# A change to a kernel

A Trainium2 kernel in raw Bass. Each change is traced through the code before it is run; then its result is given, and at the end why.

## The inputs

From the reference program:

~~~python
kernel_name = 'mk_macaron_d1_jaxref_r4_074989'
_drawn_inputs = setup_inputs
def setup_inputs(seed: int=0):
    np.random.seed(seed)
    _w = jnp.asarray
    def _L0_attn_setup():
        import jax, jax.numpy as jnp
        import numpy as np
        B, S, D, H = (4, 512, 256, 16)
        DH = D // H
        key = jax.random.key(seed)
        ks = jax.random.split(key, 9)
        sc = 0.02
        return {'x': jax.random.normal(ks[0], (B, S, D), jnp.float32), 'WQ': jax.random.normal(ks[1], (D, D), jnp.float32) * sc, 'bQ': jax.random.normal(ks[2], (D,), jnp.float32) * sc, 'WK': jax.random.normal(ks[3], (D, D), jnp.float32) * sc, 'bK': jax.random.normal(ks[4], (D,), jnp.float32) * sc, 'WV': jax.random.normal(ks[5], (D, D), jnp.float32) * sc, 'bV': jax.random.normal(ks[6], (D,), jnp.float32) * sc, 'WO': jax.random.normal(ks[7], (DH, D), jnp.float32) * sc, 'bO': jax.random.normal(ks[8], (D,), jnp.float32) * sc}
    _L0_attn_in = _L0_attn_setup()
    def _L0_ffn_setup():
        import jax, jax.numpy as jnp
        import numpy as np
        N_EXPERTS = 16
        TOP_K = 4
        HIDDEN = 256
        INTER = 128
        B, S = (2, 256)
        key = jax.random.key(seed)
        k1, k2, k3, k4, k5 = jax.random.split(key, 5)
        return {'hidden_states': jax.random.normal(k1, (B, S, HIDDEN), dtype=jnp.float32), 'gate_w': jax.random.normal(k2, (N_EXPERTS, HIDDEN), dtype=jnp.float32) * 0.02, 'w1': jax.random.normal(k3, (N_EXPERTS, HIDDEN, INTER), dtype=jnp.float32) * 0.02, 'w3': jax.random.normal(k4, (N_EXPERTS, HIDDEN, INTER), dtype=jnp.float32) * 0.02, 'w2': jax.random.normal(k5, (N_EXPERTS, INTER, HIDDEN), dtype=jnp.float32) * 0.02}
    _L0_ffn_in = _L0_ffn_setup()
    _d = {'L0_attn_x': _L0_attn_in['x'], 'L0_attn_WQ': _L0_attn_in['WQ'], 'L0_attn_bQ': _L0_attn_in['bQ'], 'L0_attn_WK': _L0_attn_in['WK'], 'L0_attn_bK': _L0_attn_in['bK'], 'L0_attn_WV': _L0_attn_in['WV'], 'L0_attn_bV': _L0_attn_in['bV'], 'L0_attn_WO': _L0_attn_in['WO'], 'L0_attn_bO': _L0_attn_in['bO'], 'L0_ffn_gate_w': _L0_ffn_in['gate_w'], 'L0_ffn_w1': _L0_ffn_in['w1'], 'L0_ffn_w3': _L0_ffn_in['w3'], 'L0_ffn_w2': _L0_ffn_in['w2']}
    _x0 = _d['L0_attn_x']
    _d['L0_attn_x'] = jax.random.normal(jax.random.fold_in(jax.random.key(seed), 1), (4, 1024, 256), dtype=_x0.dtype)
    del _x0
    return _d
def setup_inputs(seed=0):
    import zlib
    import numpy as np
    out = dict(_drawn_inputs(seed))
    spreads = {}
    factors = {'L0_attn_WQ': 8.0,
     'L0_attn_bQ': 8.0,
     'L0_attn_WK': 8.0,
     'L0_attn_bK': 8.0,
     'L0_attn_WV': 6.879,
     'L0_attn_bV': 8.0,
     'L0_attn_WO': 5.379,
     'L0_ffn_gate_w': 8.0,
     'L0_ffn_w1': 8.0,
     'L0_ffn_w3': 8.0,
     'L0_ffn_w2': 8.0}
    for name, (base, spread) in spreads.items():
        noise = np.random.default_rng([zlib.crc32(name.encode()), seed]).standard_normal(out[name].shape)
        drawn = base * np.exp(spread * noise) if base else spread * noise
        out[name] = jnp.asarray(drawn.astype(out[name].dtype))
    for name, factor in factors.items():
        out[name] = (out[name] * factor).astype(out[name].dtype)
    return out
~~~

## The kernel

This version passes the check below. Parts that the changes do not touch are left out, as marked.

~~~python
from contextlib import ExitStack
import concourse.bass as bass
from concourse import mybir
F32 = mybir.dt.float32
F32R = mybir.dt.float32r
BF16 = mybir.dt.bfloat16
ALU = mybir.AluOpType
ACT = mybir.ActivationFunctionType
AX = mybir.AxisListType
P = 128
B, S, D = 4, 1024, 256
TOKENS = B * S
# ... lines 13 to 21 left out
H, DH = 16, 16
QUAD = 4
QUADS = H // QUAD
QT = S // P
HALF = 512
# ... lines 27 to 29 left out
Q_PART = [0, 0, 1, 0, 2, 1]
K_PART = [0, 1, 0, 2, 0, 1]
SROWS = DH * len(Q_PART)
MROWS = 2
class Steps:
    def __init__(self, eng, sem):
        self.eng, self.sem, self.n, self.base = eng, sem, 0, 0
    def then(self, ins, alone=False):
        ins.then_inc(self.sem, 1)
        self.n += 1
        self.eng.wait_ge(self.sem, self.base + self.n)
        if alone:
            self.eng.sem_inc(self.sem, 1)
            self.n += 1
class Norm:
    def __init__(self, nc, ctx, name):
        def sb(n, shape, dt):
            return ctx.enter_context(nc.sbuf_tensor(f"{name}_{n}", shape, dt))
        def sem(n):
            return ctx.enter_context(nc.semaphore(f"{name}_{n}"))
# ... lines 50 to 68 left out
    def vector_stats(self, dve, steps, x_res, c):
        for j in range(CHUNK_TILES):
            ins = dve.bn_stats(self.stats[:, j, :], x_res[:, bass.ds(c * CHUNK_TILES + j, 1), :])
        steps.then(ins, alone=True)
# ... lines 73 to 75 left out
        dve.tensor_scalar(self.veps[:, :], self.mv[:, :, 1], EPS, None, ALU.add).then_inc(self.veps_ready, 1)
# ... lines 77 to 82 left out
    def vector_apply(self, dve, steps, x_res, c, k):
# ... lines 84 to 89 left out
        for j in range(CHUNK_TILES):
            dve.tensor_scalar(self.xn[:, j, :].rearrange("p (a d) -> p a d", a=1),
                              x_res[:, bass.ds(c * CHUNK_TILES + j, 1), :],
                              self.mv[:, j, 0:1], self.rstd[:, j:j + 1],
                              ALU.subtract, ALU.mult).then_inc(self.xn_ready, 1)
# ... lines 95 to 100 left out
    def scalar_start(self, act):
        act.sem_inc(self.xt_ready, 2)
    def scalar_copy(self, act, j, k):
        act.wait_ge(self.turned_ready, k * CHUNK_TILES + j + 1)
        act.activation(self.xt[:, :, j * P:(j + 1) * P],
                       self.turned[:, j % 2, 0:KT * P].rearrange("p (h t) -> p h t", h=KT),
                       ACT.Copy).then_inc(self.xt_ready, 1)
    def scalar_hi(self, act, k, par):
        act.wait_ge(self.xt_ready, (k + 1) * CHUNK_TILES + 2)
        act.activation(self.xt_hi[:, bass.ds(par, 1), :, :], self.xt[:, :, :].rearrange("p (a h) t -> p a h t", a=1),
                       ACT.Copy).then_inc(self.hi_ready, 1)
# ... lines 112 to 119 left out
def ffn(nc, name, x_in, x_res, ident, gate_w, w1, w3, w2, out):
    with ExitStack() as ctx:
        def sb(n, shape, dt):
            return ctx.enter_context(nc.sbuf_tensor(f"{name}_{n}", shape, dt))
        def ps(n, shape):
            return ctx.enter_context(nc.psum_tensor(f"{name}_{n}", shape, F32))
        def sem(n):
            return ctx.enter_context(nc.semaphore(f"{name}_{n}"))
# ... lines 128 to 152 left out
        o_ps = ps("o_ps", [P, 2, HALF])
# ... lines 154 to 160 left out
        steps_sem = sem("steps")
# ... lines 162 to 179 left out
        def _(sp):
            def load_weights(g):
                if g >= 2:
                    sp.wait_ge(w_lo_ready, g - 1)
# ... lines 184 to 189 left out
                sp.dma_start(w_stage[:, g % 2, :, 2 * n:], w2[es].rearrange("e p d -> p e d")).then_inc(w_loaded[g % 2], 16)
            sp.dma_start(gate_rows[:, :], gate_w).then_inc(gate_loaded, 16)
            if x_in is not None:
                x_view = x_in.rearrange("b (c j p) d -> (b c) p j d", p=P, j=CHUNK_TILES)
                sp.dma_start(x_res[:, 0:CHUNK_TILES, :], x_view[0]).then_inc(x_loaded[0], 16)
            load_weights(0)
            load_weights(1)
            if x_in is not None:
                for c in range(1, CHUNKS):
                    sp.dma_start(x_res[:, c * CHUNK_TILES:(c + 1) * CHUNK_TILES, :], x_view[c]).then_inc(x_loaded[c], 16)
            for g in range(2, E // WGROUP):
                load_weights(g)
            if out is not None:
                out_view = out.rearrange("b (c j p) d -> (b c) p j d", p=P, j=CHUNK_TILES)
                for c in range(CHUNKS):
                    sp.wait_ge(o_free[0], E * (c + 1) + 1)
                    sp.wait_ge(o_free[1], E * (c + 1) + 1)
                    sp.dma_start(out_view[c], x_res[:, c * CHUNK_TILES:(c + 1) * CHUNK_TILES, :]).then_inc(stored, 16)
                sp.wait_ge(stored, 16 * CHUNKS)
        @block.gpsimd
        def _(pool):
# ... lines 211 to 219 left out
        def _(act):
            norm.scalar_start(act)
            act.sem_inc(g_free, 2)
            def prepare(k, par, e):
# ... lines 224 to 227 left out
                if e == 8:
                    act.wait_ge(logit_turned, k + 1)
                    act.activation(logit_t[:, :], norm.turned[:, 0, 0:P], ACT.Copy).then_inc(logit_copied, 1)
            def expert(n, par):
# ... lines 232 to 236 left out
                act.activation(act_hi[:, par, :], act_f[:, par, :], ACT.Copy).then_inc(act_hi_ready, 1)
            def cut_weights(g):
                act.wait_ge(w_loaded[g % 2], 16 * w_dmas * (g // 2 + 1))
                act.activation(w_hi[:, g * WGROUP:(g + 1) * WGROUP, :], w_stage[:, g % 2, :, :],
                               ACT.Copy).then_inc(w_hi_ready, 1)
# ... lines 242 to 257 left out
        def _(dve):
            steps = Steps(dve, steps_sem)
            dve.sem_inc(u_free, 2)
            dve.sem_inc(o_free[0], 1)
            dve.sem_inc(o_free[1], 1)
            dve.memset(ones[:, :], 1.0)
            steps.then(dve.memset(gate_t[:, :, :], 0.0))
            def router(k, par, part):
                if part == 0:
# ... lines 267 to 271 left out
                    dve.sem_inc(logit_taken, 1)
# ... lines 273 to 309 left out
            def add_half(n, c, par, e, half):
                dve.wait_ge(o_ready[half], n + 3)
                dve.wait_ge(o_free[half], n + 1)
                for j in (2 * half, 2 * half + 1):
                    xs = x_res[:, bass.ds(c * CHUNK_TILES + j, 1), :]
                    ins = dve.scalar_tensor_tensor(
# ... lines 316 to 318 left out
                ins.then_inc(o_free[half], 1)
            def expert(n, par, before):
                dve.wait_ge(g_free, n + 3)
                dve.wait_ge(u_ready, n + 1)
                dve.tensor_tensor(act_f[:, par, :], u_ps[:, par, :], silu[:, par, :], ALU.mult).then_inc(u_free, 1)
# ... lines 324 to 360 left out
            at = steps.n
            chunk(0, True, True)
            per = steps.n - at
            with dve.Fori(1, CHUNKS - 1) as c:
                at = steps.n
# ... lines 366 to 370 left out
            for half in range(2):
                add_half(n - 1, CHUNKS - 1, (CHUNKS - 1) % 2, E - 1, half)
        @block.tensor
        def _(pe):
            pe.sem_inc(o_ready[0], 2)
            pe.sem_inc(o_ready[1], 2)
            pe.wait_ge(gate_loaded, 16)
            for h in range(KT):
                ins = pe.transpose(norm.turned[:, 0, h * E:(h + 1) * E], gate_rows[:, h * P:(h + 1) * P], ident[0:E, 0:E])
            ins.then_inc(gate_turned, 1)
            pe.wait_ge(gate_ready, 1)
            def prepare(k, e):
                if 2 <= e < 2 + CHUNK_TILES:
                    norm.tensor_turn(pe, ident, e - 2, k)
# ... lines 385 to 391 left out
                if e == 9:
                    pe.wait_ge(logit_copied, k + 1)
                    pe.transpose(norm.turned[:, 1, 0:P], logit_t[:, :], ident[:, :]).then_inc(logit_ready, 1)
            def up(n, par, xpar, e, c):
# ... lines 396 to 399 left out
                for i, (dst, free, ready) in enumerate(((g_ps, g_free, g_ready), (u_ps, u_free, u_ready))):
                    pe.wait_ge(free, n + 1)
                    for h in range(KT):
                        ws = slice((i * KT + h) * INTER, (i * KT + h + 1) * INTER)
                        xs = [t[:, bass.ds(xpar, 1), h, :].rearrange("p a t -> p (a t)") for t in (norm.xt_hi, norm.xt_lo)]
                        ins = three_passes(pe, dst[:, par, :], w_hi[:, e, ws], w_lo[:, e, ws],
                                           xs[0], xs[1], h == 0, h == KT - 1)
                    ins.then_inc(ready, 1)
            def down(n, par, e):
                pe.wait_ge(act_hi_ready, n + 1)
                pe.wait_ge(act_lo_ready, n + 1)
                for half in range(2):
                    pe.wait_ge(o_free[half], n + 1)
                    for j in (2 * half, 2 * half + 1):
                        ts = slice(j * P, (j + 1) * P)
                        ins = three_passes(pe, o_ps[:, half, (j % 2) * D:(j % 2 + 1) * D],
                                           act_hi[:, par, ts], act_lo[:, par, ts],
                                           w_hi[:, e, 2 * KT * INTER:], w_lo[:, e, 2 * KT * INTER:], True, True)
                    ins.then_inc(o_ready[half], 1)
            for e in range(E):
                prepare(0, e)
            def chunk(c, first, prep):
                for e in range(E):
                    n = c * E + e
                    up(n, e % 2, c % 2, e, c)
                    if e or not first:
# ... lines 426 to 429 left out
            with pe.Fori(1, CHUNKS - 1) as c:
# ... lines 431 to 433 left out
def project(nc, x_res, v_res, ident, weights, biases, parts):
    with ExitStack() as ctx:
        def sb(n, shape, dt):
            return ctx.enter_context(nc.sbuf_tensor(f"proj_{n}", shape, dt))
        def sem(n):
            return ctx.enter_context(nc.semaphore(f"proj_{n}"))
# ... lines 440 to 448 left out
        qk_ps = ctx.enter_context(nc.psum_tensor("proj_qk_ps", [P, 4, HALF], F32))
        v_ps = ctx.enter_context(nc.psum_tensor("proj_v_ps", [P, 2, HALF], F32))
# ... lines 451 to 453 left out
        steps_sem = sem("steps")
# ... lines 455 to 466 left out
        def _(sp):
            for i, w in enumerate(weights):
                sp.dma_start(w_stage[:, i, :, :], w.rearrange("(k p) n -> p k n", p=P)).then_inc(loaded, 16)
            with nc.allow_non_contiguous_dma(reason="two columns of biases"):
                for i in range(2):
                    sp.dma_start(bias_cols[:, i, :], biases[i].rearrange("(k p) -> p k", p=P)).then_inc(loaded, 16)
            for i in range(2):
                sp.dma_start(bias_v[:, i, :], biases[2].rearrange("(a d) -> a d", a=1).broadcast_to([P, D])).then_inc(loaded, 16)
            def store(c):
                for i in range(4):
                    sp.wait_ge(third_ready, c * 4 + i + 3)
                    sp.dma_start(parts[i // 2, :, (i % 2) * P:(i % 2 + 1) * P, bass.ds(c * CHUNK, CHUNK)]
                                 .rearrange("r p t -> p r t"), cut[:, i, :, :]).then_inc(stored[i], 16)
            with sp.Fori(0, CHUNKS) as c:
                store(c)
            for i in range(4):
                sp.wait_ge(stored[i], 16 * (CHUNKS + 1))
        @block.scalar
        def _(act):
            norm.scalar_start(act)
            for s in stored:
                act.sem_inc(s, 16)
            act.sem_inc(whole_ready, 2)
            act.sem_inc(first_ready, 4)
            def second(n, i):
                act.wait_ge(rest_ready, n + 1)
                act.activation(cut[:, i, 1, :], rest[:, i % 2, :], ACT.Copy).then_inc(second_ready, 1)
            def take(c):
                for i in range(4):
                    n = c * 4 + i
                    act.wait_ge(qk_ready, n + 1)
                    if i >= 2:
                        act.wait_ge(rest_ready, n - 1)
                    act.activation(whole[:, i % 2, :], qk_ps[:, i, :], ACT.Identity,
                                   bias=bias_cols[:, i // 2, i % 2:i % 2 + 1]).then_inc(whole_ready, 1)
                    act.wait_ge(stored[i], 16 * (c + 1))
                    act.activation(cut[:, i, 0, :], qk_ps[:, i, :], ACT.Identity,
                                   bias=bias_cols[:, i // 2, i % 2:i % 2 + 1]).then_inc(first_ready, 1)
                    if i >= 2:
                        second(n - 2, i - 2)
# ... lines 507 to 512 left out
            act.activation(w_hi[:, :, :, :], w_stage[:, :, :, :], ACT.Copy).then_inc(w_hi_ready, 1)
            with act.Fori(0, CHUNKS - 1) as c:
                take(c)
# ... lines 516 to 518 left out
            take(CHUNKS - 1)
# ... lines 520 to 522 left out
        def _(pool):
            norm.pool_start(pool)
            norm.pool_root(pool, 0)
            def take(c):
                for i in range(4):
                    n = c * 4 + i
                    pool.wait_ge(whole_ready, n + 3)
                    pool.wait_ge(first_ready, n + 5)
                    pool.wait_ge(third_ready, n + 1)
                    pool.tensor_tensor(rest[:, i % 2, :], whole[:, i % 2, :], cut[:, i, 0, :],
                                       ALU.subtract).then_inc(rest_ready, 1)
            with pool.Fori(0, CHUNKS - 1) as c:
                norm.pool_root(pool, c + 1)
                take(c)
            take(CHUNKS - 1)
        @block.vector
        def _(dve):
            steps = Steps(dve, steps_sem)
            dve.sem_inc(v_free, 2)
            dve.memset(v_res[:, :, :, DH:DH + 1], 1.0)
# ... lines 543 to 549 left out
            def take_values(c, v):
                dve.wait_ge(v_ready, c * 2 + v + 1)
                dve.tensor_tensor(v_res[:, bass.ds(c * CHUNK_TILES + 2 * v, 2), :, 0:DH],
                                  v_ps[:, v, :].rearrange("p (j h d) -> p j h d", j=2, h=H),
                                  bias_v[:, :, :].rearrange("p j (h d) -> p j h d", h=H),
                                  ALU.add).then_inc(v_free, 1)
            dve.sem_inc(third_ready, 2)
            prepare_x(0)
            per = steps.n
# ... lines 559 to 564 left out
            with dve.Fori(0, CHUNKS - 1) as c:
                steps.base = c * per
# ... lines 567 to 574 left out
                assert steps.n == 2 * per
# ... lines 576 to 580 left out
        def _(pe):
            def turn(k):
                for j in range(CHUNK_TILES):
                    norm.tensor_turn(pe, ident, j, k)
# ... lines 585 to 596 left out
            def values(c, par):
# ... lines 598 to 605 left out
                    ins.then_inc(v_ready, 1)
            turn(0)
            pe.wait_ge(w_hi_ready, 1)
            pe.wait_ge(w_lo_ready, 1)
            with pe.Fori(0, CHUNKS // 2 - 1) as pair:
                for par in range(2):
                    c = pair * 2 + par
                    project_chunk(c)
                    turn(c + 1)
                    values(c, par)
            project_chunk(CHUNKS - 2)
            turn(CHUNKS - 1)
            values(CHUNKS - 2, 0)
            project_chunk(CHUNKS - 1)
            values(CHUNKS - 1, 1)
def attention(nc, x_res, v_res, ident, ident_b, mask_qk, mask_kq, wo, bo, parts):
    with ExitStack() as ctx:
        def sb(n, shape, dt):
            return ctx.enter_context(nc.sbuf_tensor(f"attn_{n}", shape, dt))
        def ps(n, shape):
            return ctx.enter_context(nc.psum_tensor(f"attn_{n}", shape, F32))
        def sem(n):
            return ctx.enter_context(nc.semaphore(f"attn_{n}"))
# ... lines 629 to 643 stand in the diff
        a_ps = ps("a_ps", [P, 2, HALF])
        b_ps = ps("b_ps", [P, 2, S])
        o_ps = ps("o_ps", [P, S])
        wo_zeroed = sem("wo_zeroed")
# ... lines 648 to 666 stand in the diff
        AHEAD = 20
# ... lines 668 to 680 stand in the diff
            def take(self):
                bank, number = (self.odd + self.n) % 2, self.base + self.n
                self.n += 1
# ... lines 684 to 689 stand in the diff
        @block.sync
        def _(sp):
            def load(b, q):
                for rows, i, order in ((k_rows, 1, K_PART), (q_rows, 0, Q_PART)):
                    for g, part in enumerate(order):
                        src = parts[i, part, q * QUAD * DH:(q + 1) * QUAD * DH, bass.ds(b * S, S)]
                        sp.dma_start(rows[q][g * DH:(g + 1) * DH, :, :],
                                     src.rearrange("(h d) t -> d h t", d=DH)).then_inc(qk_loaded[q], 16)
            def load_max(u, q):
                sp.wait_ge(max_cut, u + 1)
                for r in range(MROWS):
# ... lines 701 to 711 stand in the diff
                for q in range(QUADS):
# ... lines 713 to 761 stand in the diff
        @block.vector
        def _(dve):
            steps = Steps(dve, steps_sem)
# ... lines 765 to 781 stand in the diff
            def join_maxima(q):
                dve.wait_ge(a_free, ring.base + ring.n + 2)
                dve.tensor_tensor(max_a[:, q % 2, :, QT // 2:], max_a[:, q % 2, :, QT // 2:], max_b[:, :, :],
                                  ALU.max).then_inc(max_ready, 1)
            def cut_maxima():
                bank, number = ring.take()
                dve.wait_ge(a_ready, number + 1)
                ins = dve.tensor_scalar(neg_max[:, :], a_ps[0:QUAD * QT, bank, 0:P], -1.0, None, ALU.mult)
                ins.then_inc(a_free, 1)
# ... lines 791 to 817 stand in the diff
                    ins = dve.tensor_copy(z_t[:, i, :], a_ps[:, bank, 0:P])
# ... lines 819 to 824 stand in the diff
                    xs = x_res[:, bass.ds(b * QT + 2 * i, 2), :]
                    dve.tensor_tensor(xs, xs, a_ps[:, bank, :].rearrange("p (j d) -> p j d", j=2),
                                      ALU.add).then_inc(a_free, 1)
            for item in maxima:
                query_maxima(item, 0)
            join_maxima(0)
            for i, item in enumerate(maxima[:early]):
# ... lines 832 to 839 stand in the diff
                        query_maxima(maxima[early + n], q + 1)
                elif more2:
                    query_maxima(maxima[n - AHEAD], q + 2)
                if more and n == AHEAD - 1:
# ... lines 844 to 862 stand in the diff
                assert steps.n - at == per, (steps.n - at, per)
            steps.base = (B - 2) * per
            sequence(B - 1, True)
        @block.tensor
# ... lines 867 to 930 stand in the diff
                    pe.wait_ge(z_ready, b + 1)
# ... lines 932 to 986 stand in the diff
def constants(nc, ident, ident_b, mask_qk, mask_kq):
    with ExitStack() as ctx:
        filled = ctx.enter_context(nc.semaphore("filled"))
        made = ctx.enter_context(nc.semaphore("made"))
        block = ctx.enter_context(nc.Block())
        @block.gpsimd
        def _(pool):
            for t in (ident, ident_b, mask_qk, mask_kq):
                ins = pool.memset(t[:, :], 0.0)
                ins.then_inc(filled, 1)
            pool.wait_ge(filled, 4)
            for t in (ident, ident_b):
                pool.affine_select(out=t[:, :], in_=t[:, :], compare_op=ALU.not_equal, fill=1.0, base=0,
                                   pattern=[[-1, P]], channel_multiplier=1).then_inc(made, 1)
            pool.affine_select(out=mask_qk[:, :], in_=mask_qk[:, :], compare_op=ALU.is_ge, fill=NEG, base=0,
                               pattern=[[-1, P]], channel_multiplier=1).then_inc(made, 1)
            pool.affine_select(out=mask_kq[:, :], in_=mask_kq[:, :], compare_op=ALU.is_ge, fill=NEG, base=0,
                               pattern=[[1, P]], channel_multiplier=-1).then_inc(made, 1)
            pool.wait_ge(made, 4)
def program(nc, x, wq, bq, wk, bk, wv, bv, wo, bo, gate_w, w1, w3, w2, out):
    with ExitStack() as ctx:
        def sb(n, shape, dt):
            return ctx.enter_context(nc.sbuf_tensor(n, shape, dt))
        x_res = sb("x_res", [P, TILES, D], F32)
        ident = sb("ident", [P, P], F32)
        ident_b = sb("ident_b", [P, P], BF16)
        mask_qk = sb("mask_qk", [P, P], BF16)
        mask_kq = sb("mask_kq", [P, P], BF16)
        constants(nc, ident, ident_b, mask_qk, mask_kq)
        ffn(nc, "ffn1", x, x_res, ident, gate_w, w1, w3, w2, None)
        parts = nc.dram_tensor("qk_parts", [2, 3, D, TOKENS], BF16, kind="Internal").ap()
        with nc.sbuf_tensor("v_res", [P, TILES, H, DH + 1], F32) as v_res:
            project(nc, x_res, v_res, ident, (wq, wk, wv), (bq, bk, bv), parts)
            attention(nc, x_res, v_res, ident, ident_b, mask_qk, mask_kq, wo, bo, parts)
        ffn(nc, "ffn2", None, x_res, ident, gate_w, w1, w3, w2, out)
_INS = ["L0_attn_x", "L0_attn_WQ", "L0_attn_bQ", "L0_attn_WK", "L0_attn_bK", "L0_attn_WV", "L0_attn_bV",
        "L0_attn_WO", "L0_attn_bO", "L0_ffn_gate_w", "L0_ffn_w1", "L0_ffn_w3", "L0_ffn_w2"]
def kernel(**inputs):
# ... lines 1025 to 1034 left out
    args.append(nc.dram_tensor("out_0_dram", (B, S, D), F32, kind="ExternalOutput").ap())
# ... lines 1036 to 1038 left out
~~~

## The check

Each version is built for the chip and then run in the instruction-level simulator with its race detector on. The run must end, and the outputs must be finite and agree with the reference within bounds. A version can fail by a data race, a semaphore race, a deadlock, NaN or inf, wrong values, a read of memory that it has not written, or a refusal by the build. The simulator fills memory that was never written with NaN and refuses most reads of bytes that still belong to an earlier tile.

## Change 1, to the kernel above

~~~diff
--- before.py
+++ after.py
@@ -629,15 +629,16 @@
         q_rows = [sb(f"q_rows{q}", [P, QUAD, S], BF16) for q in range(QUADS)]
         k_rows = [sb(f"k_rows{q}", [P, QUAD, S], BF16) for q in range(QUADS)]
         v_now = sb("v_now", [P, QUADS, QT, QUAD * (DH + 1)], F32)
-        prob = sb("prob", [P, 2, QUAD, S], F32)
+        prob = [sb(f"prob{i}", [P, QUAD, S - i * P], F32) for i in range(3)]
         max_a = sb("max_a", [P, 2, QUAD, QT], F32)
         max_b = sb("max_b", [P, QUAD, QT // 2], F32)
         neg_max = sb("neg_max", [QUAD * QT, P], F32)
         max_parts = sb("max_parts", [QUAD * QT, MROWS, P], BF16)
         o_sb = sb("o_sb", [P, S], F32)
-        inv = sb("inv", [P, QT // 2, QUAD], F32)
-        weighted = sb("weighted", [P, QT // 2, QUAD, DH], F32)
-        summed = sb("summed", [P, QT // 2, DH], F32)
+        values = sb("values", [P, QT, QUAD, DH + 1], F32)
+        inv = sb("inv", [P, QT, QUAD, 1], F32)
+        weighted = sb("weighted", [P, QT, QUAD, DH], F32)
+        pairs = sb("pairs", [P, QT, 2, DH], F32)
         z = sb("z", [P, QT, 32], F32)
         z_t = sb("z_t", [P, 2, P], F32)
         wo_block = sb("wo_block", [P, QT // 2, D], F32)
@@ -648,19 +649,23 @@
         wo_loaded = sem("wo_loaded")
         qk_loaded = [sem(f"qk_loaded{q}") for q in range(QUADS)]
         ones_ready = sem("ones_ready")
+        o_zeroed = sem("o_zeroed")
         a_ready = sem("a_ready")
         a_free = sem("a_free")
         b_ready = sem("b_ready")
-        p_ready = sem("p_ready")
+        b_free = sem("b_free")
         v_copied = sem("v_copied")
         pv_ready = sem("pv_ready")
         o_copied = sem("o_copied")
+        inv_ready = sem("inv_ready")
+        values_taken = sem("values_taken")
         max_ready = sem("max_ready")
         max_cut = sem("max_cut")
         max_loaded = sem("max_loaded")
         z_ready = sem("z_ready")
         z_turned = sem("z_turned")
         steps_sem = sem("steps")
+        pool_steps_sem = sem("pool_steps")
         block = ctx.enter_context(nc.Block())
         scored = [(kt, h) for kt in range(QT) for h in range(QUAD)]
         steps_n = len(scored)
@@ -668,13 +673,17 @@
         maxima = [(h, QT - 1 - kt) for kt, h in scored]
         maxima = maxima[AHEAD:] + maxima[:AHEAD]
         early = steps_n - AHEAD
+        LEAD = 12
+        COPY_AT, TURN_AT, INVERT_AT, OUTPUT_AT = 2, 5, 6, 10
         a_chunks = QUAD * (QT + QT // 2)
         a_early = sum(1 + (qt >= QT // 2) for _, qt in maxima[:early])
-        a_start = sum(1 + (qt >= QT // 2) for _, qt in maxima[early:early + QUAD])
+        a_start = sum(1 + (qt >= QT // 2) for _, qt in maxima[early:early + LEAD])
         a_first = a_chunks + a_early + 1 + a_start
-        a_unit = a_chunks + 1 + 2
+        a_unit = a_chunks + 1
         a_seq = QUADS * a_unit + 2 + QT // 2
         assert a_seq % 2 == 0
+        b_unit = steps_n + 1
+        assert b_unit * QUADS % 2 == 0
         class Ring:
             def __init__(self):
                 self.base, self.n, self.odd = 0, 0, 0
@@ -684,6 +693,12 @@
                 return bank, number
             def sequence(self, b):
                 self.base, self.n, self.odd = a_first + b * a_seq, 0, a_first % 2
+        def b_place(b, q, n, first=False):
+            at = q * b_unit + n - 1 + (n > TURN_AT) + (first and n <= TURN_AT)
+            return at % 2, b * QUADS * b_unit + at
+        def b_place_values(b, q, more):
+            at = (q + 1) * b_unit + (TURN_AT if more else -1)
+            return at % 2, b * QUADS * b_unit + at
         def halves(qt):
             keys = (qt + 1) * P
             return [(f, min(HALF, keys - f), f + HALF >= keys) for f in range(0, keys, HALF)]
@@ -701,11 +716,12 @@
                     sp.dma_start(q_rows[q][SROWS + r:SROWS + r + 1, :, :].rearrange("p h (t c) -> p (h t) c", c=P),
                                  max_parts[:, r, :]).then_inc(max_loaded, 16)
             load(0, 0)
+            load(0, 1)
             sp.wait_ge(wo_zeroed, 1)
             for j in range(QT // 2):
                 sp.dma_start(wo_block[32 * j:32 * j + DH, j, :], wo).then_inc(wo_loaded, 16)
                 sp.dma_start(wo_block[32 * j + DH:32 * j + DH + 1, j, :], bo.rearrange("(a d) -> a d", a=1)).then_inc(wo_loaded, 16)
-            for q in range(1, QUADS):
+            for q in range(2, QUADS):
                 load(0, q)
             load_max(0, 0)
             def sequence(b, last):
@@ -713,49 +729,96 @@
                     if not last or q < QUADS - 1:
                         load_max(b * QUADS + q + 1, (q + 1) % QUADS)
                     if not last:
-                        sp.wait_ge(b_ready, (b * QUADS + q + 1) * steps_n)
+                        sp.wait_ge(b_ready, b_place(b, q, steps_n - 1)[1] + 1)
                         load(b + 1, q)
             with sp.Fori(0, B - 1) as b:
                 sequence(b, False)
             sequence(B - 1, True)
         @block.gpsimd
         def _(pool):
+            steps = Steps(pool, pool_steps_sem)
+            pool.sem_inc(z_turned, 1)
+            pool.sem_inc(values_taken, 1)
+            for q in range(QUADS):
+                ins = pool.memset(k_rows[q][SROWS:SROWS + MROWS, :, :], 1.0)
+            ins.then_inc(ones_ready, 1)
+            pool.wait_ge(ones_ready, 1)
             def copy(b, q):
                 pool.tensor_copy(v_now[:, q, :, :],
                                  v_res[:, bass.ds(b * QT, QT), q * QUAD:(q + 1) * QUAD, :]
                                  .rearrange("p t h d -> p t (h d)")).then_inc(v_copied, 1)
+            def head_sum(b, q):
+                pool.wait_ge(inv_ready, b * QUADS + q + 1)
+                ins = pool.tensor_tensor(weighted[:, :, :, :], values[:, :, :, 0:DH],
+                                         inv[:, :, :, :].broadcast_to([P, QT, QUAD, DH]), ALU.mult)
+                ins.then_inc(values_taken, 1)
+                pool.wait_ge(values_taken, b * QUADS + q + 2)
+                steps.then(pool.tensor_tensor(pairs[:, :, :, :], weighted[:, :, 0:2, :], weighted[:, :, 2:4, :], ALU.add))
+                if q == 0:
+                    pool.wait_ge(z_turned, b + 1)
+                    steps.then(pool.tensor_tensor(z[:, :, 0:DH], pairs[:, :, 0, :], pairs[:, :, 1, :], ALU.add))
+                    return
+                steps.then(pool.tensor_tensor(z[:, :, 0:DH], z[:, :, 0:DH], pairs[:, :, 0, :], ALU.add))
+                ins = pool.tensor_tensor(z[:, :, 0:DH], z[:, :, 0:DH], pairs[:, :, 1, :], ALU.add)
+                if q < QUADS - 1:
+                    steps.then(ins)
+                else:
+                    ins.then_inc(z_ready, 1)
             for q in range(QUADS):
                 copy(0, q)
-            with pool.Fori(1, B) as b:
+            steps.then(pool.memset(z[:, :, :], 0.0))
+            steps.then(pool.memset(z[:, :, DH:DH + 1], float(H)))
+            def sequence(b, last):
                 for q in range(QUADS):
-                    pool.wait_ge(pv_ready, ((b - 1) * QUADS + q + 1) * QT + 2)
-                    copy(b, q)
+                    if not last:
+                        pool.wait_ge(pv_ready, (b * QUADS + q + 1) * QT + 2)
+                        copy(b + 1, q)
+                    head_sum(b, q)
+            at = steps.n
+            per = 2 + 3 * (QUADS - 2) + 2
+            with pool.Fori(0, B - 1) as b:
+                steps.base = b * per
+                sequence(b, False)
+                assert steps.n - at == per, (steps.n - at, per)
+            steps.base = (B - 2) * per
+            sequence(B - 1, True)
         @block.scalar
         def _(act):
-            act.sem_inc(p_ready, 2)
+            act.sem_inc(b_free, 2)
             act.sem_inc(o_copied, 1)
-            def exponentials(u, n):
+            def exponentials(b, q, n, first=False):
                 kt, h = scored[n]
-                act.wait_ge(b_ready, u * steps_n + n + 1)
-                act.wait_ge(pv_ready, u * QT + kt + 1)
-                act.activation(prob[:, kt % 2, h, kt * P:], b_ps[:, n % 2, kt * P:], ACT.Exp,
-                               scale=float(DH) ** -0.5).then_inc(p_ready, 1)
+                b, q = b + q // QUADS, q % QUADS
+                slot, number = b_place(b, q, n, first)
+                act.wait_ge(b_ready, number + 1)
+                if h == 0 and kt != 2:
+                    act.wait_ge(pv_ready, (b * QUADS + q) * QT + (kt if kt > 2 else kt + 1))
+                at = (kt - kt % 3) * P
+                act.activation(prob[kt % 3][:, h, at:], b_ps[:, slot, kt * P:], ACT.Exp,
+                               scale=float(DH) ** -0.5).then_inc(b_free, 1)
+            def finish(b, q, n, more):
+                u = b * QUADS + q
+                if n == COPY_AT:
+                    act.wait_ge(pv_ready, (u + 1) * QT + 2)
+                    act.activation(o_sb[:, :], o_ps[:, :], ACT.Copy).then_inc(o_copied, 1)
+                if n == TURN_AT:
+                    slot, number = b_place_values(b, q, more)
+                    act.wait_ge(b_ready, number + 1)
+                    act.wait_ge(values_taken, u + 1)
+                    act.activation(values[:, :, :, :],
+                                   b_ps[:, slot, :].rearrange("p (t h r) -> p t h r", t=QT, h=QUAD)[:, :, :, 0:DH + 1],
+                                   ACT.Copy).then_inc(b_free, 1)
             def sequence(b, last):
                 for q in range(QUADS):
-                    u = b * QUADS + q
                     more = not last or q < QUADS - 1
-                    for n in range(QUAD, steps_n):
-                        exponentials(u, n)
-                    if more:
-                        exponentials(u + 1, 0)
-                        exponentials(u + 1, 1)
-                    act.wait_ge(pv_ready, (u + 1) * QT + 2)
-                    act.activation(o_sb[:, :], o_ps[:, :], ACT.Copy).then_inc(o_copied, 1)
-                    if more:
-                        exponentials(u + 1, 2)
-                        exponentials(u + 1, 3)
-            for n in range(QUAD):
-                exponentials(0, n)
+                    for n in range(LEAD, steps_n):
+                        exponentials(b, q, n)
+                    for n in range(LEAD):
+                        if more:
+                            exponentials(b, q + 1, n)
+                        finish(b, q, n, more)
+            for n in range(LEAD):
+                exponentials(0, 0, n, True)
             with act.Fori(0, B - 1) as b:
                 sequence(b, False)
             sequence(B - 1, True)
@@ -765,17 +828,12 @@
             ring = Ring()
             dve.sem_inc(a_free, 2)
             dve.memset(wo_block[:, :, :], 0.0).then_inc(wo_zeroed, 1)
-            for q in range(QUADS):
-                dve.memset(k_rows[q][SROWS:SROWS + MROWS, :, :], 1.0)
-            dve.memset(o_ps[:, :], 0.0).then_inc(ones_ready, 1)
-            steps.then(dve.memset(z[:, :, :], 0.0))
-            steps.then(dve.memset(z[:, :, DH:DH + 1], float(H)))
+            dve.memset(o_ps[:, :], 0.0).then_inc(o_zeroed, 1)
             def query_maxima(item, q):
                 h, qt = item
-                for half, _ in enumerate(halves(qt)):
+                for half, (_, keys, _) in enumerate(halves(qt)):
                     bank, number = ring.take()
                     dve.wait_ge(a_ready, number + 1)
-                    keys = halves(qt)[half][1]
                     dst = max_b[:, h, qt - QT // 2:qt - QT // 2 + 1] if half else max_a[:, q % 2, h, qt:qt + 1]
                     ins = dve.tensor_reduce(dst, a_ps[:, bank, 0:keys], AX.X, ALU.max)
                     ins.then_inc(a_free, 1)
@@ -791,27 +849,11 @@
                 dve.wait_ge(a_free, number + 3)
                 steps.then(dve.tensor_copy(max_parts[:, 0, :], neg_max[:, :]))
                 dve.tensor_tensor(max_parts[:, 1, :], neg_max[:, :], max_parts[:, 0, :], ALU.subtract).then_inc(max_cut, 1)
-            def head_sum(q):
-                for half in range(2):
-                    bank, number = ring.take()
-                    dve.wait_ge(a_ready, number + 1)
-                    o = a_ps[:, bank, :].rearrange("p (t h r) -> p t h r", t=QT // 2, h=QUAD)
-                    steps.then(dve.reciprocal(inv[:, :, :], o[:, :, :, DH:DH + 1].rearrange("p t h r -> p t (h r)")))
-                    ins = dve.tensor_tensor(weighted[:, :, :, :], o[:, :, :, 0:DH],
-                                            inv[:, :, :].rearrange("p t (h r) -> p t h r", r=1)
-                                            .broadcast_to([P, QT // 2, QUAD, DH]), ALU.mult)
-                    ins.then_inc(a_free, 1)
-                    dve.wait_ge(a_free, number + 3)
-                    zs = z[:, half * QT // 2:(half + 1) * QT // 2, 0:DH]
-                    dst = summed[:, :, :] if q else zs
-                    ins = dve.tensor_reduce(dst, weighted[:, :, :, :].rearrange("p t h d -> p t d h"), AX.X, ALU.add)
-                    if q:
-                        steps.then(ins)
-                        ins = dve.tensor_tensor(zs, zs, summed[:, :, :], ALU.add)
-                    steps.then(ins)
-                if q == QUADS - 1:
-                    dve.sem_inc(z_ready, 1)
-            def add_output(b):
+            def invert(b, q, more):
+                dve.wait_ge(b_free, b_place_values(b, q, more)[1] + 3)
+                dve.wait_ge(values_taken, b * QUADS + q + 1)
+                dve.reciprocal(inv[:, :, :, :], values[:, :, :, DH:DH + 1]).then_inc(inv_ready, 1)
+            def take_z():
                 for i in range(2):
                     bank, number = ring.take()
                     dve.wait_ge(a_ready, number + 1)
@@ -819,6 +861,7 @@
                     ins.then_inc(a_free, 1)
                 dve.wait_ge(a_free, number + 3)
                 dve.sem_inc(z_turned, 1)
+            def add_output(b):
                 for i in range(QT // 2):
                     bank, number = ring.take()
                     dve.wait_ge(a_ready, number + 1)
@@ -832,8 +875,6 @@
                 query_maxima(item, 1)
                 if i == 1:
                     cut_maxima()
-            for item in maxima[early:early + QUAD]:
-                query_maxima(item, 1)
             def beside(q, n, more, more2):
                 if n < AHEAD:
                     if more:
@@ -844,19 +885,26 @@
                     join_maxima(q + 1)
                 if more and n == AHEAD + 1:
                     cut_maxima()
+            for n in range(LEAD):
+                beside(0, n, True, True)
             def sequence(b, last):
                 ring.sequence(b)
                 for q in range(QUADS):
                     more = not last or q < QUADS - 1
                     more2 = not last or q < QUADS - 2
-                    for n in range(QUAD, steps_n):
+                    for n in range(LEAD, steps_n):
                         beside(q, n, more, more2)
-                    for n in range(QUAD):
-                        beside(q + 1, n, more2, None)
-                    head_sum(q)
-                add_output(b)
+                    for n in range(LEAD):
+                        if more:
+                            beside(q + 1, n, more2, None)
+                        if n == INVERT_AT:
+                            invert(b, q, more)
+                        if q == QUADS - 1 and n == OUTPUT_AT:
+                            take_z()
+                        if q == QUADS - 1 and n == OUTPUT_AT + 1:
+                            add_output(b)
             at = steps.n
-            per = QUADS * 1 + 2 * 2 + 3 * 2 * 3
+            per = QUADS
             with dve.Fori(0, B - 1) as b:
                 steps.base = b * per
                 sequence(b, False)
@@ -867,64 +915,71 @@
         def _(pe):
             ring = Ring()
             pe.sem_inc(pv_ready, 2)
-            def query_major(item, q):
+            def query_major(item, half, q):
                 h, qt = item
+                if half == len(halves(qt)):
+                    return
                 q %= QUADS
-                for first, keys, diagonal in halves(qt):
-                    bank, number = ring.take()
-                    pe.wait_ge(a_free, number + 1)
-                    ins = pe.matmul(a_ps[:, bank, 0:keys], q_rows[q][0:SROWS, h, qt * P:(qt + 1) * P],
-                                    k_rows[q][0:SROWS, h, first:first + keys], start=True, stop=not diagonal)
-                    if diagonal:
-                        ins = pe.matmul(a_ps[:, bank, keys - P:keys], ident_b[:, :], mask_qk[:, :],
-                                        start=False, stop=True)
-                    ins.then_inc(a_ready, 1)
-            def key_major(u, n, q):
+                first, keys, diagonal = halves(qt)[half]
+                bank, number = ring.take()
+                pe.wait_ge(a_free, number + 1)
+                ins = pe.matmul(a_ps[:, bank, 0:keys], q_rows[q][0:SROWS, h, qt * P:(qt + 1) * P],
+                                k_rows[q][0:SROWS, h, first:first + keys], start=True, stop=not diagonal)
+                if diagonal:
+                    ins = pe.matmul(a_ps[:, bank, keys - P:keys], ident_b[:, :], mask_qk[:, :],
+                                    start=False, stop=True)
+                ins.then_inc(a_ready, 1)
+            def key_major(b, q, n, half, first=False):
                 kt, h = scored[n]
-                pe.wait_ge(p_ready, u * steps_n + n + 1)
+                b, q = b + q // QUADS, q % QUADS
+                at, end = max(half * HALF, kt * P), (half + 1) * HALF
+                if at >= end:
+                    return
+                slot, number = b_place(b, q, n, first)
+                diagonal = at == kt * P
+                if diagonal:
+                    pe.wait_ge(b_free, number + 1)
                 rows = SROWS + MROWS
-                keys = k_rows[q][0:rows, h, kt * P:(kt + 1) * P]
-                for first in range(0, S, HALF):
-                    at = max(first, kt * P)
-                    if at >= first + HALF:
-                        continue
-                    diagonal = at == kt * P
-                    ins = pe.matmul(b_ps[:, n % 2, at:first + HALF], keys, q_rows[q][0:rows, h, at:first + HALF],
-                                    start=True, stop=not diagonal)
-                    if diagonal:
-                        ins = pe.matmul(b_ps[:, n % 2, at:at + P], ident_b[:, :], mask_kq[:, :], start=False, stop=True)
-                ins.then_inc(b_ready, 1)
-            def weigh(u, kt, q):
-                pe.wait_ge(p_ready, u * steps_n + (kt + 1) * QUAD + 2)
-                if kt == 0:
+                ins = pe.matmul(b_ps[:, slot, at:end], k_rows[q][0:rows, h, kt * P:(kt + 1) * P],
+                                q_rows[q][0:rows, h, at:end], start=True, stop=not diagonal)
+                if diagonal:
+                    ins = pe.matmul(b_ps[:, slot, at:at + P], ident_b[:, :], mask_kq[:, :], start=False, stop=True)
+                if end == S:
+                    ins.then_inc(b_ready, 1)
+            QUARTER = HALF // 2
+            def weigh(b, q, kt, piece, first=False):
+                begin = kt * P // QUARTER * QUARTER + piece * QUARTER
+                at, end = max(begin, kt * P), begin + QUARTER
+                if begin >= S:
+                    return
+                u = b * QUADS + q
+                if piece == 0:
+                    pe.wait_ge(b_free, b_place(b, q, (kt + 1) * QUAD - 1, first)[1] + 3)
+                if kt == 0 and piece == 0:
                     pe.wait_ge(v_copied, u + 1)
                     pe.wait_ge(o_copied, u + 1)
-                for first in range(0, S, HALF):
-                    at = max(first, kt * P)
-                    if at >= first + HALF:
-                        continue
-                    for h in range(QUAD):
-                        ins = pe.matmul(o_ps[32 * h:32 * h + DH + 1, at:first + HALF],
-                                        v_now[:, q, kt, h * (DH + 1):(h + 1) * (DH + 1)],
-                                        prob[:, kt % 2, h, at:first + HALF],
-                                        start=(kt == 0), stop=(kt == (first + HALF) // P - 1))
-                ins.then_inc(pv_ready, 1)
+                for h in range(QUAD):
+                    ins = pe.matmul(o_ps[32 * h:32 * h + DH + 1, at:end],
+                                    v_now[:, q, kt, h * (DH + 1):(h + 1) * (DH + 1)],
+                                    prob[kt % 3][:, h, at - kt % 3 * P:end - kt % 3 * P],
+                                    start=(kt == 0 and at % HALF == 0),
+                                    stop=(kt == (at // HALF + 1) * HALF // P - 1))
+                if end == S:
+                    ins.then_inc(pv_ready, 1)
             def turn_maxima(u, q):
                 bank, number = ring.take()
                 pe.wait_ge(a_free, number + 1)
                 pe.wait_ge(max_ready, u + 1)
                 pe.transpose(a_ps[0:QUAD * QT, bank, 0:P], max_a[:, q % 2, :, :].rearrange("p h t -> p (h t)"),
                              ident[:, :]).then_inc(a_ready, 1)
-            def turn_values(u):
-                for half in range(2):
-                    bank, number = ring.take()
-                    pe.wait_ge(a_free, number + 1)
-                    pe.wait_ge(o_copied, u + 2)
-                    for t in range(QT // 2):
-                        qt = half * QT // 2 + t
-                        ins = pe.transpose(a_ps[:, bank, t * P:(t + 1) * P], o_sb[:, qt * P:(qt + 1) * P], ident[:, :])
-                    ins.then_inc(a_ready, 1)
-            def output(b):
+            def turn_values(b, q, more):
+                slot, number = b_place_values(b, q, more)
+                pe.wait_ge(b_free, number + 1)
+                pe.wait_ge(o_copied, b * QUADS + q + 2)
+                for qt in range(QT):
+                    ins = pe.transpose(b_ps[:, slot, qt * P:(qt + 1) * P], o_sb[:, qt * P:(qt + 1) * P], ident[:, :])
+                ins.then_inc(b_ready, 1)
+            def turn_z(b):
                 for i in range(2):
                     bank, number = ring.take()
                     pe.wait_ge(a_free, number + 1)
@@ -932,55 +987,70 @@
                     pe.transpose(a_ps[:, bank, 0:P],
                                  z[:, i * QT // 2:(i + 1) * QT // 2, :].rearrange("p t d -> p (t d)"),
                                  ident[:, :]).then_inc(a_ready, 1)
-                pe.wait_ge(z_turned, b + 1)
+            def output(b):
+                pe.wait_ge(z_turned, b + 2)
                 for i in range(QT // 2):
                     bank, number = ring.take()
                     pe.wait_ge(a_free, number + 1)
                     pe.matmul(a_ps[:, bank, :], z_t[:, i // 2, :],
                               wo_block[:, 2 * (i % 2):2 * (i % 2) + 2, :].rearrange("p j d -> p (j d)"),
                               start=True, stop=True).then_inc(a_ready, 1)
-            def step(b, u, q, n, more, more2):
+            def step(b, q, n, more, more2, first=False):
+                u = b * QUADS + q
                 if n == 0:
                     pe.wait_ge(max_loaded, 16 * MROWS * (u + 1))
-                key_major(u, n, q % QUADS)
+                beside = None
                 if n < AHEAD:
                     if more:
-                        query_major(maxima[early + n], q + 1)
+                        beside = maxima[early + n], q + 1
                 elif more2:
                     if n == AHEAD:
                         pe.wait_ge(qk_loaded[(q + 2) % QUADS], 16 * 12 * (b + 1 + (q + 2) // QUADS))
-                    query_major(maxima[n - AHEAD], q + 2)
+                    beside = maxima[n - AHEAD], q + 2
+                kt, h = scored[n]
+                for half in range(2):
+                    if beside:
+                        query_major(beside[0], half, beside[1])
+                    key_major(b, q, n, half, first)
                 if more and n == AHEAD + 1:
                     turn_maxima(u + 1, q + 1)
-                kt, h = scored[n]
-                if h == QUAD - 1 and kt:
-                    weigh(u, kt - 1, q)
+                if h == 0 and kt >= 2:
+                    weigh(b, q % QUADS, kt - 2, 3, first)
+                if h > 0 and kt >= 1:
+                    weigh(b, q % QUADS, kt - 1, h - 1, first)
             pe.wait_ge(ones_ready, 1)
+            pe.wait_ge(o_zeroed, 1)
             pe.wait_ge(qk_loaded[0], 16 * 12)
             for item in maxima:
-                query_major(item, 0)
+                for half in range(2):
+                    query_major(item, half, 0)
             pe.wait_ge(qk_loaded[1], 16 * 12)
             for i, item in enumerate(maxima[:early]):
-                query_major(item, 1)
+                for half in range(2):
+                    query_major(item, half, 1)
                 if i == 1:
                     turn_maxima(0, 0)
-            for n in range(QUAD):
-                step(0, 0, 0, n, True, True)
+            for n in range(LEAD):
+                step(0, 0, n, True, True, True)
             pe.wait_ge(wo_loaded, 16 * QT)
             def sequence(b, last):
                 ring.sequence(b)
                 for q in range(QUADS):
-                    u = b * QUADS + q
                     more = not last or q < QUADS - 1
                     more2 = not last or q < QUADS - 2
-                    for n in range(QUAD, steps_n):
-                        step(b, u, q, n, more, more2)
-                    weigh(u, QT - 1, q)
-                    if more:
-                        for n in range(QUAD):
-                            step(b, u + 1, q + 1, n, more2, None)
-                    turn_values(u)
-                output(b)
+                    for n in range(LEAD, steps_n):
+                        step(b, q, n, more, more2)
+                    for n in range(LEAD):
+                        if more:
+                            step(b + (q + 1) // QUADS, (q + 1) % QUADS, n, more2, None)
+                        if n == 1:
+                            weigh(b, q, QT - 1, 0)
+                        if n == TURN_AT:
+                            turn_values(b, q, more)
+                        if q == QUADS - 1 and n == OUTPUT_AT:
+                            turn_z(b)
+                        if q == QUADS - 1 and n == OUTPUT_AT + 1:
+                            output(b)
             with pe.Fori(0, B - 1) as b:
                 sequence(b, False)
             sequence(B - 1, True)
~~~

### Trace

1. Hunks, in order.
 - Buffers: `prob` becomes three tensors of `S - i * P` columns. `values`, `pairs` are new, `inv`, `weighted` are wider, `summed` goes.
 - Semaphores: `o_zeroed`, `b_free`, `inv_ready`, `values_taken`, `pool_steps` are new; `p_ready` goes.
 - Constants: `LEAD = 12`, the `*_AT` constants, `a_start`, `a_unit`, `b_unit`, `b_place`, `b_place_values`.
 - SP: `load(0, 1)` is earlier and the wait before `load(b + 1, q)` changes.
 - Pool: takes the ones, the `z` memsets and `head_sum`.
 - ACT: three-deep `prob`, copies of `o_sb` and of turned values.
 - DVE: `invert`, `take_z`, `add_output`; `per = QUADS`.
 - PE: halves interleaved, `weigh` cut into pieces, values turned into `b_ps`.

2. Space, per partition.
 - `q_rows` + `k_rows` 65536, `v_now` 8704, `prob` 16384+14336+12288 = 43008.
 - Maxima buffers 256+64+512+512, `o_sb` 4096, `values` 2176, `inv` 128, `weighted` 2048, `pairs` 1024, `z` 1024, `z_t` 1024, `wo_block` 4096.
 - Outside: `x_res` 32768, `v_res` 34816, constants 1280.
 - Sum 203072. The Trainium skill's SBUF page gives about 208 KiB usable, so about 9,800 bytes are spare. PSUM stays 2+4+2 banks.

3. Does the `b_ps` order agree on PE and ACT?
 - First unit, `first=True`: n=0..5 gives 0..5, and n=6..31 gives 6..31.
 - Unit q=1: n=0 is 33-1 = 32, n=5 is 37. The values of q=0 are 33+5 = 38, and n=6 is 33+6-1+1 = 39. No gap, no repeat.
 - Sequence edge: q=3, n=31 is 130; next b, n=0 is 132-1 = 131, slot 1 both ways since 132 is even. Values of q=3 are 137, between n=5 (136) and n=6 (138).
 - Last unit without `more`: 4*33-1 = 131 after 130. PE issues `turn_values` after step 5, ACT runs `finish` after exponential 5, so both keep this order.

4. Is a slot overwritten early? `b_free` starts at 2, and item m leaves it at m+3. PE waits `number + 1`, which needs item m-2 consumed. The wait sits only in the diagonal half. For kt<4 that is half 0, issued first; for kt>=4 half 0 returns and half 1 is diagonal. `b_ready` rises only at `end == S`, and matmuls complete in program order. ACT reads one two-bank slot while PE writes the other, so no bank collision.

5. `prob` reuse. kt uses buffer kt%3. `pv_ready` after weigh (u,kt') is 2+8u+kt'+1.
 - For kt>2 the wait 8u+kt gives kt' = kt-3, the last user.
 - kt=0 waits 8u+1: previous kt'=6, right buffer. kt=1 waits 8u+2: kt'=7, right. kt=2 has no wait, but its former user kt'=5 is covered by kt=1's wait.
 - Columns: write from (kt-kt%3)*128, read from `at - kt % 3 * P`; both are kt*128 less the buffer's offset.

6. Pieces of `weigh`. kt=0: begins 0, 256, 512, 768 at n=5,6,7,8. kt=1: 128–256 at n=9, then 256, 512, with 768 at n=12. kt=2: three pieces, n=13..15. kt=7: 896–1024, once after n=1 of the next unit. `pv_ready` rises in order, at n=8, 12, 15. Every column is covered once. Exponential n=12 needs weigh 0, issued at PE n=8, and n=16 needs weigh 1 from n=12: no cycle.

7. Is `start=(kt == 0 and at % HALF == 0)` enough? Start clears the has_written bits of the whole bank in the quadrant, per the PSUM page. Pieces 0 and 512 do that for each head's own quadrant; pieces 256 and 768 find clear bits and overwrite. kt=1 accumulates after kt=0's last piece. The old sum is saved first: kt=0 waits `o_copied` u+1. Unwritten rows of `o_ps` hold DVE's zeros, ordered by `o_zeroed`.

8. `o_sb` and `values`. ACT copies `o_sb` after exponential 2, waiting for 8(u+1)+2, i.e. weigh 7, which PE issues after n=1. PE's turn waits `o_copied` u+2. The next `o_sb` copy follows ACT's wait on that turn's `b_ready`. `values` waits `values_taken` u+1, the multiply of u-1. DVE's reciprocal waits `b_free` at the values' number +3, and `inv` is guarded by the same `values_taken`. Pool waits `inv_ready`, hence ACT's copy too. Operands reach Pool in SBUF only, never PSUM.

9. Pool's own order. The GPSIMD page denies a barrier between Pool instructions; here multiply, pair sum and each `z` add are followed by waits, and dependent operands stay on the same partitions. The one add without a self-wait is q=3's, with `z_ready`. The next write of `pairs` waits `inv_ready` of b+1, and DVE reaches that only after `take_z`, whose turn waited `z_ready`. Step counts: 2+3+3+2 = 10, matching `per`; the last sequence has base 20, n=13, 33 = 2+30+1. DVE: one prologue step, 4 each trip; base 8, n=6 gives 14 = 1+12+1.

10. The four ones memsets carry only one increment, on the last. Could `k_rows[0]` be unfinished? Partitions 96–97 lie in one Q7 core, and each Q7 is a strict FIFO, so the last memset's completion follows the others.

11. `z_turned` is raised by Pool once and by DVE per b. Could increments mix? DVE's first needs `z_ready`, which follows Pool's start increment; PE waits b+2, Pool b+1 before rewriting `z`. Causally ordered.

12. The `a_ps` ring. Prologue 48 + early + 1 + twelve items, same on both sides. A unit takes items 24..31, 0..11, 12..23: 48 chunks, plus one for the maxima; with 6 at the end of a trip, 4*49+6 = 202, even. `turn_z` after n=10 meets `take_z` after n=10, and `output` meets `add_output` after 11. In the final unit both sides skip `beside`.

13. Cycle at the end of a unit? PE at `turn_z` needs Pool, which needs DVE's `invert` at n=6, which needs ACT's copy at n=5; PE has issued all that. `load(b + 1, q)` waits for key_major n=31, the last reader of those rows; query reads ended a unit earlier. `max_parts` is rewritten at n=21, after PE's `max_loaded` wait at n=0.

14. Shapes. The Pool multiply has [P,8,4,16] with mergeable t,h strides; `pairs` has three free dims. The ACT read likewise merges t and h. Nothing is oversized.

15. No fault found. The riskiest access is the exponential into `prob[2]` without its own wait, closed by kt=1's wait on weigh 7. Residual doubt lies in the space figure and in unseen builder rules. The forecast is a pass.

Verdict before the run: it passes the check (chance of passing: 86 in 100).

### Result

The version passed the check.

## Why change 1 passed

A near version failed with a data race:

~~~text
RaceCondition: Serialization hazard (Pool instruction with Q7 core 0 writing SBUF partitions 96-111 then Pool instruction with Q7 core 6 writing SBUF partitions 96-111): the earlier instruction is Pool instruction #84 and engine Pool is only synchronized with Pool instructions through #80 when the current instruction issues; two Q7 cores both reading, or both writing, the same 16 SBUF partitions at the same time can corrupt data and hang the Pool engine (seen on trn2 hardware). Make the Pool engine wait for the earlier instruction's completion before it issues the current one.
Earlier instruction:
[cut]
~~~

From that version to this one:

~~~diff
--- before.py
+++ after.py
@@ -650,4 +650,5 @@
         qk_loaded = [sem(f"qk_loaded{q}") for q in range(QUADS)]
         ones_ready = sem("ones_ready")
+        o_zeroed = sem("o_zeroed")
         a_ready = sem("a_ready")
         a_free = sem("a_free")
@@ -742,4 +743,5 @@
                 ins = pool.memset(k_rows[q][SROWS:SROWS + MROWS, :, :], 1.0)
             ins.then_inc(ones_ready, 1)
+            pool.wait_ge(ones_ready, 1)
             def copy(b, q):
                 pool.tensor_copy(v_now[:, q, :, :],
@@ -827,5 +829,5 @@
             dve.sem_inc(a_free, 2)
             dve.memset(wo_block[:, :, :], 0.0).then_inc(wo_zeroed, 1)
-            dve.memset(o_ps[:, :], 0.0).then_inc(ones_ready, 1)
+            dve.memset(o_ps[:, :], 0.0).then_inc(o_zeroed, 1)
             def query_maxima(item, q):
                 h, qt = item
@@ -961,5 +963,6 @@
                                     v_now[:, q, kt, h * (DH + 1):(h + 1) * (DH + 1)],
                                     prob[kt % 3][:, h, at - kt % 3 * P:end - kt % 3 * P],
-                                    start=(kt == 0), stop=(kt == (end - 1) // P))
+                                    start=(kt == 0 and at % HALF == 0),
+                                    stop=(kt == (at // HALF + 1) * HALF // P - 1))
                 if end == S:
                     ins.then_inc(pv_ready, 1)
@@ -1016,5 +1019,6 @@
                 if h > 0 and kt >= 1:
                     weigh(b, q % QUADS, kt - 1, h - 1, first)
-            pe.wait_ge(ones_ready, 2)
+            pe.wait_ge(ones_ready, 1)
+            pe.wait_ge(o_zeroed, 1)
             pe.wait_ge(qk_loaded[0], 16 * 12)
             for item in maxima:
~~~

The fragile place is the pair of neighbours on Pool: the ones memsets and the first `copy(0, q)`. `SROWS` is 16 * 6 = 96, so `k_rows[q][SROWS:SROWS + MROWS, :, :]` starts at partition 96. Cores are counted from the operand's start, so core 0 serves partitions 96-111 there. `v_now` starts at partition 0, so in the copy core 6 writes them.

Nothing in the near version makes Pool wait between the two. Its message names exactly this: core 0 writing 96-111, then core 6, with Pool synchronized only through #80 while the earlier instruction is #84. The pair is likely the last memset and the first copy; the detail is cut. Four memsets after #80 would fit.

`pool.wait_ge(ones_ready, 1)` closes it. Moving the DVE increment to `o_zeroed` means only the last memset can meet that wait; the PE then waits for both semaphores. The same diff also narrows `start=(kt == 0)`, which the message does not report: by the PSUM page, a start at column 256 would clear the bits of columns 0-255 in that bank and quadrant, so the pieces of kt=1 would overwrite there instead of adding. Step 7 of the trace checked the narrowed form. The deciding rule comes from the message: two Q7 cores writing the same 16 partitions need a wait, and it is a hazard on trn2. The GPSIMD page agrees that consecutive Pool instructions are no barrier between cores.

In the kernel before the change the DVE wrote the ones, so Pool had no such pair.

The trace in hindsight. The forecast was right. The deciding line was not closed, though: step 9 took up Pool's own order for `head_sum` alone, and step 10 asked only whether the four memsets finish in order, saying "Partitions 96–97 lie in one Q7 core". Neither compared that core, number 0 from start 96, with core 6 of the following `copy`, nor cited `pool.wait_ge(ones_ready, 1)`. The riskiest access named, `prob[2]`, was a different one. Recounted and right: 203072 bytes, the item numbers 38 and 137, the steps 10 and 33, the ring total 202. The pass settles the doubt about space and unseen builder rules for this build; a chip was not run.

To carry over. When a Pool instruction on an operand starting at another partition is put before or after other Pool work, count the Q7 cores from each operand's start, and require a wait that only the earlier instruction's completion can meet wherever two cores write the same 16 partitions.
